# Cross-attention: residual-stream loads moved one tile further ahead, query and key preparation split into separate stages, SP queue work reordered

A Trainium2 kernel in raw Bass, reviewed for correctness before it was run.

## The reference

~~~python
import numpy as np
import jax
import jax.numpy as jnp
def _softmax(x, axis=-1):
    return jax.nn.softmax(x, axis=axis)
def _gelu(x):
    return jax.nn.gelu(x, approximate=True)
def _silu(x):
    return jax.nn.silu(x)
def _sigmoid(x):
    return jax.nn.sigmoid(x)
def _layernorm(x, axis=-1, eps=1e-05):
    m = jnp.mean(x, axis=axis, keepdims=True)
    v = jnp.var(x, axis=axis, keepdims=True)
    return (x - m) / jnp.sqrt(v + eps)
def _scatter_add(tgt, idx, src, axis=0):
    return tgt.at[idx].add(src)
def _segment_sum(src, seg, n):
    return jax.ops.segment_sum(src, seg, n)
kernel_name = 'mk_decoder_preln_d1_seqx_r4_e21386'
def setup_inputs(seed: int=0):
    np.random.seed(seed)
    _w = jnp.asarray
    def _rec_inputs():
        import jax
        import jax.numpy as jnp
        _rk = jax.random.key(seed)
        x = 7.22e-05 + 1 * jax.random.normal(jax.random.fold_in(_rk, 1), (16, 256, 512), jnp.float32)
        _lenS = 256 - jax.random.randint(jax.random.fold_in(_rk, 7), (16,), 0, max(1, 256 // 4) + 1, jnp.int32)
        _lenS2 = 256 - jax.random.randint(jax.random.fold_in(_rk, 8), (16,), 0, max(1, 256 // 4) + 1, jnp.int32)
        _ctx_2048P = jax.random.normal(jax.random.fold_in(_rk, 11), (16, 16, 512), jnp.float32)
        _ctx_2048c = jax.random.dirichlet(jax.random.fold_in(_rk, 511), 0.3 * jnp.ones((16,), jnp.float32), (16, 256))
        _ctx_2048t = jnp.einsum('bsk,bkd->bsd', _ctx_2048c, _ctx_2048P)
        _ctx_2048t = _ctx_2048t * jax.lax.rsqrt(jnp.mean(jnp.square(_ctx_2048t)) + 1e-12) * 0.953939
        ctx_2048 = 4.13588e-05 + 0.999923 * (_ctx_2048t + 0.3 * jax.random.normal(jax.random.fold_in(_rk, 611), (16, 256, 512), jnp.float32))
        return (x, ctx_2048)
    x, ctx_2048 = _rec_inputs()
    def _L0_attn_setup():
        import jax, jax.numpy as jnp
        import numpy as np
        HIDDEN = 512
        NUM_HEADS = 16
        HEAD_DIM = 128
        WINDOW = 256
        ROPE_THETA = 10000.0
        B, L = (1, 1024)
        def _apply_rotary(x, cos, sin):
            d2 = x.shape[-1] // 2
            x1, x2 = (x[..., :d2], x[..., d2:])
            return jnp.concatenate([x1 * cos - x2 * sin, x2 * cos + x1 * sin], axis=-1)
        key = jax.random.key(seed)
        k0, k1, k2, k3, k4 = jax.random.split(key, 5)
        s = 1.0 / np.sqrt(HIDDEN)
        return {'hidden_states': jax.random.normal(k0, (B, L, HIDDEN), dtype=jnp.float32), 'wq': jax.random.normal(k1, (HIDDEN, NUM_HEADS * HEAD_DIM), dtype=jnp.float32) * s, 'wk': jax.random.normal(k2, (HIDDEN, NUM_HEADS * HEAD_DIM), dtype=jnp.float32) * s, 'wv': jax.random.normal(k3, (HIDDEN, NUM_HEADS * HEAD_DIM), dtype=jnp.float32) * s, 'wo': jax.random.normal(k4, (NUM_HEADS * HEAD_DIM, HIDDEN), dtype=jnp.float32) * s}
    _L0_attn_all = _L0_attn_setup()
    _L0_attn_in = {k: v for k, v in _L0_attn_all.items() if k in ('wq', 'wk', 'wv', 'wo')}
    del _L0_attn_all
    def _L0_xattn_setup():
        import jax, jax.numpy as jnp
        import numpy as np
        N_HEAD = 8
        key = jax.random.key(seed)
        k1, k2, k3 = jax.random.split(key, 3)
        B, D, L = (4, 256, 512)
        q = jax.random.normal(k1, (B, D, L), dtype=jnp.float32)
        k = jax.random.normal(k2, (B, D, L), dtype=jnp.float32)
        v = jax.random.normal(k3, (B, D, L), dtype=jnp.float32)
        gamma = jnp.ones((), dtype=jnp.float32)
        return {'q': q, 'k': k, 'v': v, 'gamma': gamma}
    _L0_xattn_all = _L0_xattn_setup()
    _L0_xattn_in = {k: v for k, v in _L0_xattn_all.items() if k in ('gamma',)}
    del _L0_xattn_all
    def _L0_ffn_setup():
        import jax, jax.numpy as jnp
        import numpy as np
        NUM_EXPERTS = 16
        C = 1.0
        key = jax.random.key(seed)
        k1, k2, k3 = jax.random.split(key, 3)
        b, s, h = (4, 512, 512)
        return {'x': jax.random.normal(k1, (b, s, h), dtype=jnp.float32), 'router_w': jax.random.normal(k2, (h, NUM_EXPERTS), dtype=jnp.float32) * 0.02, 'router_b': jnp.zeros((NUM_EXPERTS,), dtype=jnp.float32), 'expert_w': jax.random.normal(k3, (h, h), dtype=jnp.float32) * 0.02, 'expert_b': jnp.zeros((h,), dtype=jnp.float32)}
    _L0_ffn_all = _L0_ffn_setup()
    _L0_ffn_in = {k: v for k, v in _L0_ffn_all.items() if k in ('router_w', 'router_b', 'expert_w', 'expert_b')}
    del _L0_ffn_all
    return {'x': x, 'ctx_2048': ctx_2048, 'L0_attn_wq': _L0_attn_in['wq'], 'L0_attn_wk': _L0_attn_in['wk'], 'L0_attn_wv': _L0_attn_in['wv'], 'L0_attn_wo': _L0_attn_in['wo'], 'L0_xattn_gamma': _L0_xattn_in['gamma'], 'L0_ffn_router_w': _L0_ffn_in['router_w'], 'L0_ffn_router_b': _L0_ffn_in['router_b'], 'L0_ffn_expert_w': _L0_ffn_in['expert_w'], 'L0_ffn_expert_b': _L0_ffn_in['expert_b']}
def reference(x, ctx_2048, L0_attn_wq, L0_attn_wk, L0_attn_wv, L0_attn_wo, L0_xattn_gamma, L0_ffn_router_w, L0_ffn_router_b, L0_ffn_expert_w, L0_ffn_expert_b):
    import jax
    import jax.numpy as jnp
    def _L0_attn_ref(hidden_states, wq, wk, wv, wo):
        import jax, jax.numpy as jnp
        import numpy as np
        HIDDEN = 512
        NUM_HEADS = 16
        HEAD_DIM = 128
        WINDOW = 256
        ROPE_THETA = 10000.0
        B, L = (1, 1024)
        def _apply_rotary(x, cos, sin):
            d2 = x.shape[-1] // 2
            x1, x2 = (x[..., :d2], x[..., d2:])
            return jnp.concatenate([x1 * cos - x2 * sin, x2 * cos + x1 * sin], axis=-1)
        Bsz, Ln, _ = hidden_states.shape
        dtype = hidden_states.dtype
        scale = HEAD_DIM ** (-0.5)
        def split_heads(x):
            return x.reshape(Bsz, Ln, NUM_HEADS, HEAD_DIM).transpose(0, 2, 1, 3)
        q = split_heads(hidden_states @ wq)
        k = split_heads(hidden_states @ wk)
        v = split_heads(hidden_states @ wv)
        inv_freq = 1.0 / ROPE_THETA ** (jnp.arange(0, HEAD_DIM, 2, dtype=jnp.float32) / HEAD_DIM)
        pos = jnp.arange(Ln, dtype=jnp.float32)
        freqs = pos[:, None] * inv_freq[None, :]
        cos = jnp.cos(freqs).astype(dtype)
        sin = jnp.sin(freqs).astype(dtype)
        q = _apply_rotary(q, cos, sin)
        k = _apply_rotary(k, cos, sin)
        q_pos = jnp.arange(Ln)[:, None]
        k_pos = jnp.arange(Ln)[None, :]
        valid = (k_pos > q_pos - WINDOW) & (k_pos <= q_pos)
        neg = jnp.finfo(dtype).min
        attn = jnp.einsum('bhqd,bhkd->bhqk', q, k) * scale
        attn = jnp.where(valid, attn, neg)
        attn = jax.nn.softmax(attn, axis=-1)
        out = jnp.einsum('bhqk,bhkd->bhqd', attn, v)
        out = out.transpose(0, 2, 1, 3).reshape(Bsz, Ln, NUM_HEADS * HEAD_DIM)
        return out @ wo
    def _L0_xattn_ref(q, k, v, gamma):
        import jax, jax.numpy as jnp
        import numpy as np
        N_HEAD = 8
        B, Dq, Lq = q.shape
        Dv, Lk = (v.shape[-2], v.shape[-1])
        h = N_HEAD
        dq = Dq // h
        dv = Dv // h
        qh = q.reshape(B, h, dq, Lq)
        kh = k.reshape(B, h, dq, Lk)
        vh = v.reshape(B, h, dv, Lk)
        scale = 1.0 / jnp.sqrt(jnp.asarray(dq, dtype=q.dtype))
        qk = jnp.einsum('bhdq,bhdl->bhql', qh, kh) * scale
        sm = jax.nn.softmax(qk, axis=-1)
        ret = jnp.einsum('bhql,bhdl->bhdq', sm, vh)
        ret = ret.reshape(B, Dv, Lq)
        return gamma * ret
    def _L0_ffn_ref(x, router_w, router_b, expert_w, expert_b):
        import jax, jax.numpy as jnp
        import numpy as np
        NUM_EXPERTS = 16
        C = 1.0
        b, s, h = x.shape
        bs = b * s
        k = min(int(bs * C / NUM_EXPERTS), bs)
        xf = x.reshape(bs, h)
        logits = xf @ router_w + router_b
        S = jax.nn.softmax(logits, axis=-1)
        G, idx = jax.lax.top_k(S.T, k)
        tokens = xf[idx]
        out = jnp.einsum('ekh,hd->ekd', tokens, expert_w) + expert_b
        weighted = G[..., None] * out
        y = jnp.zeros((bs, h), dtype=x.dtype).at[idx.reshape(-1)].add(weighted.reshape(-1, h))
        return y.reshape(b, s, h)
    x = x + _L0_attn_ref(_layernorm(x, axis=-1), L0_attn_wq, L0_attn_wk, L0_attn_wv, L0_attn_wo)
    x = x + _L0_xattn_ref(_layernorm(x, axis=-1), ctx_2048, ctx_2048, L0_xattn_gamma)
    x = x + _L0_ffn_ref(_layernorm(x, axis=-1), L0_ffn_router_w, L0_ffn_router_b, L0_ffn_expert_w, L0_ffn_expert_b)
    return x
_drawn_inputs = setup_inputs
def setup_inputs(seed=0):
    import zlib
    import numpy as np
    out = dict(_drawn_inputs(seed))
    spreads = {'L0_ffn_router_b': (0.0, 0.8), 'L0_ffn_expert_b': (0.0, 0.68)}
    factors = {}
    for name, (base, spread) in spreads.items():
        noise = np.random.default_rng([zlib.crc32(name.encode()), seed]).standard_normal(out[name].shape)
        drawn = base * np.exp(spread * noise) if base else spread * noise
        out[name] = jnp.asarray(drawn.astype(out[name].dtype))
    for name, factor in factors.items():
        out[name] = (out[name] * factor).astype(out[name].dtype)
    return out
~~~

## The kernel before

This version passed the check below.

Parts that the change does not touch are left out, as marked.

~~~python
import concourse.bass as bass
from concourse import mybir
from contextlib import ExitStack
import numpy as np
F32 = mybir.dt.float32
F32R = mybir.dt.float32r
BF16 = mybir.dt.bfloat16
I32 = mybir.dt.int32
ALU = mybir.AluOpType
ACT = mybir.ActivationFunctionType
AX = mybir.AxisListType
P = 128
B, L, D = 16, 256, 512
TILES = B * L // P
TB = L // P
CB = D // P
H, HD = 16, 128
HG = 4
G = H // HG
GW = HG * HD
NCH = 3 * CB + HG
KBLK = 3
XH, XD = 8, 32
XPT = P // XD
E = 16
TOPK = B * L // E
EPS = 1e-5
MASKED = -3.0e38
SCALE = HD ** -0.5
XSCALE = XD ** -0.5
CH_Q, CH_K, CH_V, CH_O = 0, CB, 2 * CB, 3 * CB
# ... lines 32 to 51 left out
def layer_norm_1(nc, x, w_all, xt, cst, wts):
# ... lines 53 to 56 left out
    with ctx:
        def sb(name, shape, dt):
            return ctx.enter_context(nc.sbuf_tensor(name, shape, dt))
        def sem(name):
            return ctx.enter_context(nc.semaphore(name))
        QUARTERS = 4
# ... lines 63 to 71 left out
        ps = [ctx.enter_context(nc.psum_tensor(f"n1ps{i}", [P, CB, P], F32)) for i in range(2)]
# ... lines 73 to 83 left out
        def _(sp):
            def load_x(i):
                sp.dma_start(x_all[:, i * per:(i + 1) * per, :], xv[:, i * per:(i + 1) * per, :]).then_inc(s_x[i], 16)
            def load_w(b, m):
                src = w_all[0, b] if isinstance(b, int) else w_all[0, bass.ds(b, 1)].rearrange("o p d -> (o p) d")
                sp.dma_start(raw[:, m, :], src).then_inc(s_raw[m], 16)
            load_x(0)
            load_w(0, 0)
            load_w(1, 1)
            for i in range(1, QUARTERS):
                load_x(i)
            def pair(j, more):
                for m in range(2):
# ... lines 97 to 129 left out
        def _(dve):
            def stats(t):
                nc.vector.bn_stats(bn[:, t, :], x_all[:, t, :]).then_inc(s_bn, 1)
            def normed(n):
                if n >= 2:
                    dve.wait_ge(s_tr, n - 1)
# ... lines 136 to 145 left out
            for i in range(QUARTERS):
# ... lines 147 to 152 left out
                rstd_of_all(nc, None, dve, rstd[:, q], tmp[:, :, q], s_var, s_sqrt, s_step, i)
                normed(i * per)
                normed(i * per + 1)
                if i + 1 < QUARTERS:
                    dve.wait_ge(s_x[i + 1], 16)
                for n in range(i * per, (i + 1) * per):
                    if n + 2 < (i + 1) * per:
                        normed(n + 2)
                    if i + 1 < QUARTERS:
                        stats(n + per)
                    rest(n)
        @block.scalar
        def _(act):
            def quarter(i):
                q = slice(0, per) if isinstance(i, int) else bass.ds(i * per, per)
                rstd_of_all(nc, act, None, rstd, tmp[:, :, q], s_var, s_sqrt, s_step, i)
                for k in range(per // 2):
                    b, m = i * (per // 2) + k, k % 2
                    if not (isinstance(b, int) and b < 2):
                        act.wait_ge(s_out[m], 8 * (b - m))
                    for t in range(TB):
# ... lines 174 to 180 left out
        def _(pe):
            pe.wait_ge(s_const, 9)
            def turn(b):
                for t in range(TB):
                    pe.wait_ge(s_xn, 2 * b + t + 1)
                    if not (isinstance(b, int) and b == 0):
                        pe.wait_ge(s_lo, 2 * b + t - 1)
                    for c in range(CB):
# ... lines 189 to 191 left out
def self_attention(nc, x, w_all, rope, xt, x1, mv2, cst, wts):
    ident, identb, mask = cst["ident"], cst["identb"], cst["mask"]
    ctx = ExitStack()
    with ctx:
        def sb(name, shape, dt):
            return ctx.enter_context(nc.sbuf_tensor(name, shape, dt))
        def pb(name):
            return ctx.enter_context(nc.psum_tensor(name, [P, 512], F32))
        def sem(name):
            return ctx.enter_context(nc.semaphore(name))
# ... lines 202 to 219 left out
        PJ = [pb(f"pj{i}") for i in range(3)]
        SC = [pb(f"sc{i}") for i in range(2)]
        TR = pb("tr")
        OB = [pb(f"ob{i}") for i in range(2)]
        s_trig = sem("a_trig")
        s_raw = [sem(f"a_raw{i}") for i in range(4)]
        s_xn = [sem(f"a_xn{i}") for i in range(2)]
        s_xi, s_xo = sem("a_xi"), sem("a_xo")
        s_blk = sem("a_blk")
        s_mul, s_rot = sem("a_mul"), sem("a_rot")
# ... lines 230 to 238 left out
        PAIRS = B // 2
        UNITS = G * PAIRS
        STEPS = UNITS * 2 * HG
        SLOTS = 16
        FRAME = [("V", 0, 0), ("V", 0, 1), ("V", 0, 2), ("V", 0, 3), ("Q", 0, 2), ("K", 0, 2), ("O", -1, 0), ("O", -1, 1),
                 ("Q", 0, 3), ("K", 0, 3), ("O", -1, 2), ("O", -1, 3), ("Q", 1, 0), ("K", 1, 0), ("Q", 1, 1), ("K", 1, 1)]
        FIRST, LAST = -4, SLOTS * UNITS + 12
# ... lines 246 to 262 left out
        def converted(s):
            f, k = s // SLOTS, s % SLOTS
            g = (f + 1) // PAIRS
            if f % PAIRS == PAIRS - 1 and 0 < g < G:
                if k < 4:
                    return [(g, "Q", k)]
# ... lines 269 to 272 left out
            g = f // PAIRS
            if f % PAIRS == 0 and 0 < g < G and k >= 12:
                return [(g, "O", k - 12)]
            return []
# ... lines 277 to 284 left out
        def _(sp):
# ... lines 286 to 294 left out
            def load_xio(u):
                src = xv if u < PAIRS else x1
                for b in range(2):
                    sp.dma_start(xio[:, b, :, :], src[2 * (u % PAIRS) + b]).then_inc(s_xi, 16)
            def store_xio(u):
                sp.wait_ge(s_x1, 4 * u + 4)
# ... lines 301 to 306 left out
            for s in range(0, LAST + 1):
                u, k = s // SLOTS, s % SLOTS
                for part in converted(s):
                    load_raw(*part)
                if k == 10 and u + 2 < UNITS:
                    sp.wait_ge(s_blk, number["K", u, 3] + 1)
                    load_xn(u + 2)
                if k == 12 and 0 < u <= UNITS:
                    store_xio(u - 1)
                    if u < UNITS:
# ... lines 317 to 322 left out
        def _(pool):
# ... lines 324 to 336 left out
            for s in range(FIRST, LAST + 1):
                if s - 1 in at and at[s - 1][0] in "QK":
                    turn_add(*at[s - 1])
                for part in converted(s):
                    w_rest(*part)
        @block.tensor
        def _(pe):
# ... lines 344 to 372 left out
            def out_projection(u, i):
# ... lines 374 to 378 left out
                for h in range(HG):
                    for k, (o, w) in enumerate(((ohi, whi), (ohi, wlo), (olo, whi))):
                        last = nc.tensor.matmul(PJ[n % 3][:, :], o[:, h, tok], w[:, CH_O + h, :],
                                                start=(h == 0 and k == 0), stop=(h == HG - 1 and k == 2))
                last.then_inc(s_blk, 1)
            def scores(a):
# ... lines 385 to 401 left out
            def weigh(a):
                u, h, b = a // 8, a % 8 // 2, a % 2
                pe.wait_ge(s_pte, a + 1)
                pe.wait_ge(s_vev, place["V", u, 2 * b + 1] + 1)
                if b == 0 and a >= 4:
                    pe.wait_ge(s_olo, a // 2 - 1)
                bank, o = OB[h % 2], b * L
# ... lines 409 to 412 left out
            for s in range(FIRST, LAST):
                if s % 2 == 0 and 0 <= s // 2 < STEPS:
                    scores(s // 2)
                if s % 2 and 0 <= (s - 3) // 2 < STEPS:
                    prob_transposes((s - 3) // 2)
                if s % 2 and 0 <= (s - 5) // 2 < STEPS:
                    weigh((s - 5) // 2)
                if s in at:
# ... lines 421 to 425 left out
        ROUND_AT = {12: ((0, 0), (0, 1)), 15: ((0, 2),), 3: ((-1, 3),)}
        REST_AT = {12: ((0, 0),), 13: ((0, 1),), 0: ((-1, 2),), 4: ((-1, 3),)}
        @block.scalar
        def _(act):
            def v_evac(u, i):
                act.wait_ge(s_blk, number["V", u, i] + 1)
                if u >= 2:
# ... lines 433 to 457 left out
            for s in range(0, LAST + 1):
                if s - 1 in at and at[s - 1][0] == "V":
                    v_evac(*at[s - 1][1:])
                for ahead, h in ROUND_AT.get(s % SLOTS, ()):
                    if 0 <= s // SLOTS + ahead < UNITS:
                        o_round(s // SLOTS + ahead, h)
                if s % 2 and 0 <= (s - 3) // 2 < STEPS:
                    pt_evac((s - 3) // 2)
                if s % 2 == 0 and 0 <= s // 2 < STEPS:
                    exps(s // 2)
                for part in converted(s):
                    w_round(*part)
        @block.vector
        def _(dve):
# ... lines 472 to 486 left out
            def residual(u, i):
                dve.wait_ge(s_xi, 32 * (u + 1))
                n = number["O", u, i]
                dve.wait_ge(s_blk, n + 1)
# ... lines 491 to 517 left out
            for s in range(FIRST, LAST + 1):
# ... lines 519 to 524 left out
                for ahead, h in REST_AT.get(s % SLOTS, ()):
                    if 0 <= s // SLOTS + ahead < UNITS:
                        o_rest(s // SLOTS + ahead, h)
                if s % 2 == 0 and 0 <= s // 2 < STEPS:
                    maxima(s // 2)
                if s % 2 and 0 <= (s - 1) // 2 < STEPS:
                    normalise((s - 1) // 2)
            dve.wait_ge(s_bn, 2 * TILES)
def cross_attention(nc, x1, ctx_in, gamma, sq, sk, mv2, mv3, x2, cst):
    ident = cst["ident"]
    ctx = ExitStack()
    with ctx:
        def sb(name, shape, dt):
            return ctx.enter_context(nc.sbuf_tensor(name, shape, dt))
        def pb(name):
            return ctx.enter_context(nc.psum_tensor(name, [P, 512], F32))
        def sem(name):
            return ctx.enter_context(nc.semaphore(name))
        PARTS = 3
        KS = PARTS * XD
        KM = KS + 2
        AHEAD = 6
        RING = 5
        STACKS = 3
        STEPS = CB * TILES
        gam = sb("gam", [P, 1], F32)
        tmp = sb("rs_tmp2", [P, 2, TILES], F32)
        rstd = sb("rstd2", [P, TILES], F32)
        shift = sb("shift2", [P, TILES], F32)
        cin = sb("cin", [P, 4, D], F32)
        xn = sb("xn2", [P, D], F32)
        qp = sb("qp", [P, 2, D], F32R)
        kp = sb("kp", [P, 2, D], F32R)
        qst = [sb(f"qst{i}", [P, XPT, D], F32R) for i in range(STACKS)]
        kst = [sb(f"kst{i}", [P, XPT, D], F32R) for i in range(STACKS)]
        vt = sb("vt", [P, 2, CB, P], F32)
        prt = [sb(f"xprt{i}", [P, XPT, D], F32) for i in range(RING)]
        nmx = sb("xnmx", [P, 2, XPT * CB], F32)
        mhi = sb("xmhi", [XPT * CB, P], F32R)
        mlo = sb("xmlo", [XPT * CB, P], F32R)
        ones = sb("xones", [P, XD], F32)
        rq = sb("xrq", [P, CB * XPT], F32)
        rrep = sb("xrrep", [P, CB, P], F32)
        osb = [sb(f"xosb{i}", [P, D], F32) for i in range(2)]
        ssb = sb("xssb", [P, D], F32)
        onm = sb("xonm", [P, D], F32)
        bn = sb("bn3", [P, 6], F32)
        SC = [pb(f"xsc{i}") for i in range(2)]
        ST = [pb(f"xst{i}") for i in range(2)]
        MX = pb("xmx")
        OB = pb("xob")
        SU = pb("xsu")
        VB = pb("xvb")
        s_shift = sem("x_shift")
        s_gam, s_var, s_sqrt, s_step = sem("x_gam"), sem("x_var"), sem("x_sqrt"), sem("x_step")
        s_xi = [sem(f"x_xi{i}") for i in range(4)]
        s_ci = [sem(f"x_ci{i}") for i in range(4)]
        s_qn, s_qhi, s_qlo = sem("x_qn"), sem("x_qhi"), sem("x_qlo")
        s_khi, s_klo = sem("x_khi"), sem("x_klo")
        s_qw, s_kw = sem("x_qw"), sem("x_kw")
        s_st = [sem(f"x_st{i}") for i in range(STACKS)]
        s_row = [sem(f"x_row{i}") for i in range(STACKS)]
        s_ones = sem("x_ones")
        s_sc, s_mx = sem("x_sc"), sem("x_mx")
        s_mt, s_mhi, s_mlo = sem("x_mt"), sem("x_mhi"), sem("x_mlo")
        s_vt, s_vte = sem("x_vt"), sem("x_vte")
        s_ts, s_exp = sem("x_ts"), sem("x_exp")
        s_pv, s_add, s_su = sem("x_pv"), sem("x_add"), sem("x_su")
        s_oe, s_se = sem("x_oe"), sem("x_se")
        s_sq, s_ri, s_rr, s_rt = sem("x_sq"), sem("x_ri"), sem("x_rr"), sem("x_rt")
        s_on, s_x2, s_bn = sem("x_on"), sem("x_x2"), sem("x_bn")
        block = ctx.enter_context(nc.Block())
        cv = ctx_in.rearrange("b (t p) d -> (b t) p d", p=P)
        x1v = x1.rearrange("b p t d -> b t p d")
        FIRST, LAST = -4 * CB, CB * (TILES + 2) + 3
        def tile(n):
            return 0 <= n < TILES
        @block.sync
        def _(sp):
            sp.dma_start(gam[:, :], gamma.rearrange("(a b) -> a b", a=1).broadcast_to([P, 1])).then_inc(s_gam, 16)
            def load(m):
                if m >= 4:
                    sp.wait_ge(s_vt, m - 3)
                    sp.wait_ge(s_klo, m - 3)
                sp.dma_start(x2[:, m, :], x1v[m // 2, m % 2]).then_inc(s_xi[m % 4], 16)
                sp.dma_start(cin[:, m % 4, :], cv[m]).then_inc(s_ci[m % 4], 16)
            def write_parts(m):
                sp.wait_ge(s_qlo, m + 1)
                sp.dma_start(sq[m % 2].rearrange("h p d -> p h d"), qp[:, :, :].bitcast(F32)).then_inc(s_qw, 16)
                sp.wait_ge(s_klo, m + 1)
                sp.dma_start(sk[m % 2].rearrange("h p d -> p h d"), kp[:, :, :].bitcast(F32)).then_inc(s_kw, 16)
            def read_stacks(m):
                sp.wait_ge(s_qw, 16 * m + 16)
                sp.wait_ge(s_kw, 16 * m + 16)
                if m >= STACKS:
                    sp.wait_ge(s_ts, 16 * (m - STACKS) + 16)
                qv = sq[m % 2].rearrange("h (j r) d -> h r j d", j=XPT)
                kv = sk[m % 2].rearrange("h (j r) d -> h r j d", j=XPT)
                for c in range(PARTS):
                    rows = slice(XD * c, XD * (c + 1))
                    sp.dma_start(qst[m % STACKS][rows, :, :].bitcast(F32), qv[c // 2]).then_inc(s_st[m % STACKS], 16)
                    sp.dma_start(kst[m % STACKS][rows, :, :].bitcast(F32), kv[c % 2]).then_inc(s_st[m % STACKS], 16)
            def max_rows(m):
                for k, (part, here) in enumerate(((mhi, s_mhi), (mlo, s_mlo))):
                    sp.wait_ge(here, m + 1)
                    row = qst[m % STACKS][KS + k:KS + k + 1, :, :].rearrange("o h (q n) -> o (h q) n", n=P)
                    sp.dma_start(row.bitcast(F32), part[:, :].bitcast(F32)).then_inc(s_row[m % STACKS], 16)
            for m in range(4):
                load(m)
            for n in range(-3, TILES):
                if tile(n + 2):
                    read_stacks(n + 2)
                if tile(n + 1):
                    max_rows(n + 1)
                if tile(n + 3):
                    write_parts(n + 3)
                if n >= 0 and tile(n + 4):
                    load(n + 4)
        @block.gpsimd
        def _(pool):
            def split(m):
                pool.wait_ge(s_qhi, m + 1)
                nc.gpsimd.tensor_tensor(qp[:, 1, :], xn[:, :], qp[:, 0, :].bitcast(F32),
                                        ALU.subtract).then_inc(s_qlo, 1)
                pool.wait_ge(s_khi, m + 1)
                nc.gpsimd.tensor_tensor(kp[:, 1, :], cin[:, m % 4, :], kp[:, 0, :].bitcast(F32),
                                        ALU.subtract).then_inc(s_klo, 1)
            def pair_sum(n, k):
                s = CB * n + 2 * k
                a, b = prt[s % RING], prt[(s + 1) % RING]
                pool.wait_ge(s_pv, s + 1)
                for h in range(XPT):
                    pool.wait_ge(s_exp, 4 * (s + 1) + h + 1)
                    nc.gpsimd.tensor_tensor(a[:, h, :], a[:, h, :], b[:, h, :], ALU.add).then_inc(s_add, 1)
            def residual(n):
                pool.wait_ge(s_on, n + 1)
                nc.gpsimd.tensor_tensor(x2[:, n, :], onm[:, :], x2[:, n, :], ALU.add).then_inc(s_x2, 1)
            for i in range(STACKS):
                nc.gpsimd.memset(kst[i][KS:KM, :, :].bitcast(F32), 1.0).then_inc(s_ones, 1)
                pool.wait_ge(s_ones, i + 1)
            nc.gpsimd.memset(ones[:, :], 1.0).then_inc(s_ones, 1)
            for n in range(-3, TILES + 2):
                if tile(n - 1):
                    pair_sum(n - 1, 1)
                if tile(n + 3):
                    split(n + 3)
                if tile(n):
                    pair_sum(n, 0)
                if tile(n - 2):
                    residual(n - 2)
        @block.tensor
        def _(pe):
            def scores(g, q):
                m, h = g // CB, g % CB
                if h == 0 and q == 0:
                    pe.wait_ge(s_st[m % STACKS], 16 * 2 * PARTS * (m // STACKS + 1))
                if 4 * g + q >= 2:
                    pe.wait_ge(s_mx, 4 * g + q - 1)
                nc.tensor.matmul(SC[q % 2][:, :], qst[m % STACKS][0:KS, h, q * P:(q + 1) * P],
                                 kst[m % STACKS][0:KS, h, :], start=True, stop=True).then_inc(s_sc, 1)
            def transposed_scores(s, h):
                n, c = s // CB, s % CB
                if c == 0 and h == 0:
                    pe.wait_ge(s_row[n % STACKS], 32 * (n // STACKS + 1))
                if 4 * s + h >= 2:
                    pe.wait_ge(s_exp, 4 * s + h - 1)
                nc.tensor.matmul(ST[h % 2][:, :], kst[n % STACKS][0:KM, h, c * P:(c + 1) * P],
                                 qst[n % STACKS][0:KM, h, :], start=True, stop=True).then_inc(s_ts, 1)
            def weigh(s):
                n, c = s // CB, s % CB
                pe.wait_ge(s_exp, 4 * s + 4)
                pe.wait_ge(s_vte, n + 1)
                if c == 0:
                    pe.wait_ge(s_oe, n)
                for h in range(XPT):
                    rows = slice(XD * h, XD * (h + 1))
                    last = nc.tensor.matmul(OB[rows, :], vt[:, n % 2, c, rows], prt[s % RING][:, h, :],
                                            start=(c == 0), stop=(c == CB - 1))
                last.then_inc(s_pv, 1)
            def sums(n, k):
                pe.wait_ge(s_add, XPT * (2 * n + k + 1))
                if k == 0:
                    pe.wait_ge(s_se, n)
                for h in range(XPT):
                    rows = slice(XD * h, XD * (h + 1))
                    last = nc.tensor.matmul(SU[rows, :], ones[:, :], prt[(CB * n + 2 * k) % RING][:, h, :],
                                            start=(k == 0), stop=(k == 1))
                last.then_inc(s_su, 1)
            def values(n):
                pe.wait_ge(s_ci[n % 4], 16 * (n // 4 + 1))
                if n >= 2:
                    pe.wait_ge(s_ri, n - 1)
                for c in range(CB):
                    last = nc.tensor.transpose(VB[:, c * P:(c + 1) * P], cin[:, n % 4, c * P:(c + 1) * P], ident[:, :])
                last.then_inc(s_vt, 1)
            def max_transposes(n):
                pe.wait_ge(s_mx, 16 * n + 16)
                pe.wait_ge(s_mlo, n)
                nc.tensor.transpose(MX[0:XPT * CB, 0:P], nmx[:, n % 2, :], ident[:, :]).then_inc(s_mt, 1)
            def sums_by_query(n):
                pe.wait_ge(s_se, n + 1)
                pe.wait_ge(s_vte, min(n + 2, TILES))
                pe.wait_ge(s_on, n)
                for q in range(CB):
                    last = nc.tensor.matmul(VB[:, q * XPT:(q + 1) * XPT], ssb[:, q * P:(q + 1) * P], ident[:, 0:P:XD],
                                            start=True, stop=True)
                last.then_inc(s_sq, 1)
            def inverses(n):
                pe.wait_ge(s_rr, n + 1)
                pe.wait_ge(s_vte, min(n + 3, TILES))
                for q in range(CB):
                    last = nc.tensor.transpose(VB[:, q * P:(q + 1) * P], rrep[:, q, :], ident[:, :])
                last.then_inc(s_rt, 1)
            def middle(n, c):
                if c == 0:
                    if tile(n - 1):
                        sums(n - 1, 0)
                    if tile(n):
                        values(n)
                if c == 1 and tile(n - 2):
                    inverses(n - 2)
                if c == 2:
                    if tile(n - 1):
                        sums(n - 1, 1)
                    if tile(n + 1):
                        max_transposes(n + 1)
                if c == 3 and tile(n - 1):
                    sums_by_query(n - 1)
            pe.wait_ge(s_ones, STACKS + 1)
            for s in range(FIRST, LAST):
                for i in range(XPT):
                    if 0 <= s + AHEAD < STEPS:
                        scores(s + AHEAD, i)
                    if 0 <= s < STEPS:
                        transposed_scores(s, i)
                    if i == 1:
                        middle(s // CB, s % CB)
                if 0 <= s - 1 < STEPS:
                    weigh(s - 1)
        @block.scalar
        def _(act):
            rstd_of_all(nc, act, None, rstd, tmp, s_var, s_sqrt, s_step, scale=XSCALE)
            act.wait_ge(s_gam, 16)
            act.wait_ge(s_shift, 1)
            def normed(m):
                act.wait_ge(s_xi[m % 4], 16 * (m // 4 + 1))
                act.wait_ge(s_qlo, m)
                nc.scalar.activation(xn[:, :], x2[:, m, :], ACT.Identity, scale=rstd[:, m:m + 1],
                                     bias=shift[:, m:m + 1]).then_inc(s_qn, 1)
            def q_round(m):
                act.wait_ge(s_qn, m + 1)
                act.wait_ge(s_qw, 16 * m)
                nc.scalar.activation(qp[:, 0, :], xn[:, :], ACT.Copy).then_inc(s_qhi, 1)
            def k_round(m):
                act.wait_ge(s_ci[m % 4], 16 * (m // 4 + 1))
                act.wait_ge(s_kw, 16 * m)
                nc.scalar.activation(kp[:, 0, :], cin[:, m % 4, :], ACT.Copy).then_inc(s_khi, 1)
            def exps(s, h):
                act.wait_ge(s_ts, 4 * s + h + 1)
                if h == 0 and s >= RING:
                    old = s - RING
                    act.wait_ge(s_pv, old + 1)
                    if old % 2 == 0:
                        act.wait_ge(s_su, old // 2 + 1)
                    else:
                        act.wait_ge(s_add, XPT * (old // 2 + 1))
                nc.scalar.activation(prt[s % RING][:, h, :], ST[h % 2][:, :], ACT.Exp).then_inc(s_exp, 1)
            def v_evac(n):
                act.wait_ge(s_vt, n + 1)
                if n >= 2:
                    act.wait_ge(s_pv, CB * (n - 1))
                nc.scalar.activation(vt[:, n % 2, :, :].rearrange("p c n -> p (c n)"), VB[:, :],
                                     ACT.Copy).then_inc(s_vte, 1)
            def output_evac(n):
                act.wait_ge(s_pv, CB * n + CB)
                if n >= 2:
                    act.wait_ge(s_on, n - 1)
                nc.scalar.activation(osb[n % 2][:, :], OB[:, :], ACT.Copy).then_inc(s_oe, 1)
            def sums_evac(n):
                act.wait_ge(s_su, 2 * n + 2)
                act.wait_ge(s_sq, n)
                nc.scalar.activation(ssb[:, :], SU[:, :], ACT.Copy).then_inc(s_se, 1)
            def max_round(n):
                act.wait_ge(s_mt, n + 1)
                if n >= 1:
                    act.wait_ge(s_row[(n - 1) % STACKS], 32 * ((n - 1) // STACKS + 1))
                nc.scalar.activation(mhi[:, :], MX[0:XPT * CB, 0:P], ACT.Copy).then_inc(s_mhi, 1)
            def repeat(n):
                act.wait_ge(s_ri, n + 1)
                act.wait_ge(s_rt, n)
                nc.scalar.activation(rrep[:, :, :].rearrange("p q (h r) -> p (q h) r", r=XD),
                                     rq[:, :].unsqueeze(2).broadcast_to([P, CB * XPT, XD]), ACT.Copy,
                                     scale=gam[:, 0:1]).then_inc(s_rr, 1)
            WORK = {(0, 1): ((repeat, -2),), (0, 2): ((v_evac, 0),), (0, 3): ((normed, 3),), (1, 0): ((output_evac, -1),), (1, 1): ((q_round, 3),),
                    (1, 2): ((k_round, 3),), (2, 2): ((max_round, 1),), (2, 3): ((sums_evac, -1),)}
            for s in range(FIRST, LAST):
                n, c = s // CB, s % CB
                for h in range(XPT):
                    if 0 <= s < STEPS:
                        exps(s, h)
                    for do, d in WORK.get((c, h), ()):
                        if tile(n + d):
                            do(n + d)
        @block.vector
        def _(dve):
            nc.vector.tensor_scalar(tmp[:, 0, :], mv2[:, :, 1], EPS, None, ALU.add).then_inc(s_var, 1)
            dve.wait_ge(s_var, 1)
            rstd_of_all(nc, None, dve, rstd[:, :], tmp, s_var, s_sqrt, s_step, scale=XSCALE)
            nc.vector.scalar_tensor_tensor(shift[:, :], mv2[:, :, 0], -1.0, rstd[:, :], ALU.mult, ALU.mult).then_inc(s_shift, 1)
            def maximum(g, q):
                m, h = g // CB, g % CB
                dve.wait_ge(s_sc, 4 * g + q + 1)
                if h == 0 and q == 0 and m >= 2:
                    dve.wait_ge(s_mt, m - 1)
                k = CB * h + q
                nc.vector.tensor_reduce(nmx[:, m % 2, k:k + 1], SC[q % 2][:, :], AX.X, ALU.max,
                                        negate=True).then_inc(s_mx, 1)
            def max_rest(n):
                dve.wait_ge(s_mhi, n + 1)
                nc.vector.tensor_tensor(mlo[:, :], MX[0:XPT * CB, 0:P], mhi[:, :].bitcast(F32),
                                        ALU.subtract).then_inc(s_mlo, 1)
            def one_over_sums(n):
                dve.wait_ge(s_sq, n + 1)
                dve.wait_ge(s_rr, n)
                nc.vector.reciprocal(rq[:, :], VB[:, 0:CB * XPT]).then_inc(s_ri, 1)
            def output(n):
                dve.wait_ge(s_rt, n + 1)
                dve.wait_ge(s_x2, n)
                nc.vector.tensor_tensor(onm[:, :], osb[n % 2][:, :], VB[:, :], ALU.mult).then_inc(s_on, 1)
            def statistics(n):
                dve.wait_ge(s_x2, n + 1)
                dve.wait_ge(s_bn, 2 * n)
                nc.vector.bn_stats(bn[:, :], x2[:, n, :]).then_inc(s_bn, 1)
            def mean_and_variance(n):
                dve.wait_ge(s_bn, 2 * n + 1)
                nc.vector.bn_aggr(mv3[:, n, :], bn[:, :]).then_inc(s_bn, 1)
            WORK = {(0, 1): ((statistics, -3),), (0, 2): ((mean_and_variance, -3),), (2, 0): ((output, -2),),
                    (2, 2): ((max_rest, 1),), (3, 3): ((one_over_sums, -1),)}
            for s in range(FIRST, LAST):
                n, c = s // CB, s % CB
                for q in range(XPT):
                    if 0 <= s + AHEAD < STEPS:
                        maximum(s + AHEAD, q)
                    for do, d in WORK.get((c, q), ()):
                        if tile(n + d):
                            do(n + d)
            dve.wait_ge(s_bn, 2 * TILES)
def expert_mix(nc, router_w, router_b, expert_w, expert_b, mv3, x2, out, cst):
    ident, tri, ones = cst["ident"], cst["tri"], cst["ones"]
    ctx = ExitStack()
    with ctx:
        def sb(name, shape, dt):
            return ctx.enter_context(nc.sbuf_tensor(name, shape, dt))
        def pb(name):
            return ctx.enter_context(nc.psum_tensor(name, [P, 512], F32))
        def sem(name):
            return ctx.enter_context(nc.semaphore(name))
        TE = TILES * E
        BITS = 30
        PER = TE // 4
        z = sb("z", [P, TILES, D], F32)
        ew = sb("ew", [P, CB, D], F32)
        ewp = [sb(f"ewp{i}", [P, CB, D], F32R) for i in range(2)]
        rw = sb("rw", [P, CB, E], F32)
        rwp = [sb(f"rwp{i}", [P, CB, E], F32R) for i in range(2)]
        eb = sb("eb", [P, D], F32)
        rb = sb("rb", [P, E], F32)
        tmp = sb("rs_tmp3", [P, 2, TILES], F32)
        rstd = sb("rstd3", [P, TILES], F32)
        xn = sb("xn3", [P, 2, D], F32)
        xp = [sb(f"xp{i}", [P, 2, CB * P], F32R) for i in range(2)]
        prob = sb("prob", [P, TILES, E], F32)
        rmax = sb("rmax", [P, TILES], F32)
        rinv = sb("rinv3", [P, TILES], F32)
# ... lines 899 to 910 left out
        TR = [pb(f"f_tr{i}") for i in range(2)]
        ZB = [pb(f"f_z{i}") for i in range(2)]
        LB = pb("f_l")
        CN = pb("f_cn")
# ... lines 915 to 960 left out
        def _(pe):
# ... lines 962 to 970 left out
            def transposes(n, t):
                pe.wait_ge(s_xn, n + 1)
                if not (isinstance(n, int) and n < 2):
                    pe.wait_ge(s_lo, n - 1)
                    pe.wait_ge(s_keep, n - 1)
# ... lines 976 to 1005 left out
        def _(act):
# ... lines 1007 to 1009 left out
            rstd_of_all(nc, act, None, rstd, tmp, s_var, s_sqrt, s_step)
            def split(n, t, more2):
                act.wait_ge(s_tr, n + 1)
                if not (isinstance(n, int) and n < 2):
                    act.wait_ge(s_lg, n - 1)
                nc.scalar.activation(xp[t][:, 0, :], TR[t][:, :], ACT.Copy).then_inc(s_hi, 1)
                act.wait_ge(s_lo, n + 1)
                nc.scalar.activation(z[:, at(n), :].rearrange("p o d -> p (o d)"), TR[t][:, :],
                                     ACT.Copy).then_inc(s_keep, 1)
            lookahead(act, lambda t: None, split)
            act.wait_ge(s_soft, 3)
            nc.scalar.activation(flat(prob[:, :, :]), flat(prob[:, :, :]), ACT.Exp).then_inc(s_exp, 1)
# ... lines 1022 to 1052 left out
        def _(dve):
# ... lines 1054 to 1061 left out
            dve.wait_ge(s_b, 32)
            def normed(n, t):
                if not (isinstance(n, int) and n < 2):
                    dve.wait_ge(s_tr, n - 1)
                nc.vector.tensor_scalar(xn[:, t, :], x2[:, at(n), :].rearrange("p o d -> p (o d)"), mv3[:, at(n), 0],
                                        rstd[:, at(n)], ALU.subtract, ALU.mult).then_inc(s_xn, 1)
            def rest(n, t, more2):
                if more2:
                    normed(n + 2, t)
                dve.wait_ge(s_hi, n + 1)
                nc.vector.tensor_tensor(xp[t][:, 1, :], TR[t][:, :], xp[t][:, 0, :].bitcast(F32),
                                        ALU.subtract).then_inc(s_lo, 1)
            lookahead(dve, lambda t: normed(t, t), rest)
            def by_tile(ap):
                return ap.unsqueeze(2).broadcast_to([P, TILES, E])
# ... lines 1077 to 1095 left out
            STEPS = 5
# ... lines 1097 to 1144 left out
            with dve.Fori(0, TILES) as n:
                nc.vector.scalar_tensor_tensor(col(z, n), col(z, n), coef[:, bass.ds(n, 1)], col(x2, n), ALU.mult,
                                               ALU.add).then_inc(s_out, 1)
def decoder_layer(nc, x, ctx_in, w_all, gamma, router_w, router_b, expert_w, expert_b, rope, out):
    xt = nc.dram_tensor("xt_scratch", [B, P, 2, CB, L], F32).ap()
    x1 = nc.dram_tensor("x1_scratch", [B, P, TB, D], F32).ap()
    sq = nc.dram_tensor("sq_scratch", [2, 2, P, D], F32).ap()
    sk = nc.dram_tensor("sk_scratch", [2, 2, P, D], F32).ap()
    ctx = ExitStack()
    with ctx:
        def sb(name, shape, dt):
            return ctx.enter_context(nc.sbuf_tensor(name, shape, dt))
# ... lines 1157 to 1160 left out
        with ExitStack() as weights:
            def wb(name, shape, dt):
                return weights.enter_context(nc.sbuf_tensor(name, shape, dt))
            def sem(name):
                return weights.enter_context(nc.semaphore(name))
# ... lines 1166 to 1169 left out
            self_attention(nc, x, w_all, rope, xt, x1, mv2, cst, wts)
        x2 = sb("x2", [P, TILES, D], F32)
        cross_attention(nc, x1, ctx_in, gamma, sq, sk, mv2, mv3, x2, cst)
        expert_mix(nc, router_w, router_b, expert_w, expert_b, mv3, x2, out, cst)
def rope_table():
    inv = (1.0 / np.power(np.float32(10000.0), np.arange(0, HD, 2, dtype=np.float32) / np.float32(HD))).astype(np.float32)
# ... lines 1176 to 1179 left out
def kernel(**inputs):
# ... lines 1181 to 1195 left out
    for name, a in feeds.items():
        a = _np.ascontiguousarray(a)
        arrays[f"in_{name}_dram"] = a
        args[name] = nc.dram_tensor(f"in_{name}_dram", a.shape, _mybir.dt.from_np(a.dtype), kind="ExternalInput").ap()
    out = nc.dram_tensor("out_0_dram", (B, L, D), _mybir.dt.float32, kind="ExternalOutput").ap()
# ... lines 1201 to 1204 left out
~~~

## The change

The change lets the query side of cross-attention run a tile earlier than the key side, so rounding, splitting and writing the query parts no longer delays the transposed-score pipeline. Loads of `x2` and `cin` become separate functions, with `x2` fetched up to five tiles ahead and paced by `s_qn`. On the SP queue, part writes and loads now come before `max_rows`, so ScalarE gets `s_qw` earlier. The `WORK` table and the Pool loop move to match.

~~~diff
--- before.py
+++ after.py
@@ -601,17 +601,19 @@
             return 0 <= n < TILES
         @block.sync
         def _(sp):
             sp.dma_start(gam[:, :], gamma.rearrange("(a b) -> a b", a=1).broadcast_to([P, 1])).then_inc(s_gam, 16)
-            def load(m):
+            def load_x(m):
+                sp.dma_start(x2[:, m, :], x1v[m // 2, m % 2]).then_inc(s_xi[m % 4], 16)
+            def load_context(m):
                 if m >= 4:
                     sp.wait_ge(s_vt, m - 3)
                     sp.wait_ge(s_klo, m - 3)
-                sp.dma_start(x2[:, m, :], x1v[m // 2, m % 2]).then_inc(s_xi[m % 4], 16)
                 sp.dma_start(cin[:, m % 4, :], cv[m]).then_inc(s_ci[m % 4], 16)
-            def write_parts(m):
+            def write_queries(m):
                 sp.wait_ge(s_qlo, m + 1)
                 sp.dma_start(sq[m % 2].rearrange("h p d -> p h d"), qp[:, :, :].bitcast(F32)).then_inc(s_qw, 16)
+            def write_keys(m):
                 sp.wait_ge(s_klo, m + 1)
                 sp.dma_start(sk[m % 2].rearrange("h p d -> p h d"), kp[:, :, :].bitcast(F32)).then_inc(s_kw, 16)
             def read_stacks(m):
                 sp.wait_ge(s_qw, 16 * m + 16)
@@ -629,24 +631,31 @@
                     sp.wait_ge(here, m + 1)
                     row = qst[m % STACKS][KS + k:KS + k + 1, :, :].rearrange("o h (q n) -> o (h q) n", n=P)
                     sp.dma_start(row.bitcast(F32), part[:, :].bitcast(F32)).then_inc(s_row[m % STACKS], 16)
             for m in range(4):
-                load(m)
+                load_x(m)
+                load_context(m)
+            load_x(4)
             for n in range(-3, TILES):
                 if tile(n + 2):
                     read_stacks(n + 2)
+                if tile(n + 3):
+                    write_queries(n + 3)
+                    write_keys(n + 3)
+                if n >= 0 and tile(n + 4):
+                    load_context(n + 4)
+                if n >= 0 and tile(n + 5):
+                    sp.wait_ge(s_qn, n + 2)
+                    load_x(n + 5)
                 if tile(n + 1):
                     max_rows(n + 1)
-                if tile(n + 3):
-                    write_parts(n + 3)
-                if n >= 0 and tile(n + 4):
-                    load(n + 4)
         @block.gpsimd
         def _(pool):
-            def split(m):
+            def q_rest(m):
                 pool.wait_ge(s_qhi, m + 1)
                 nc.gpsimd.tensor_tensor(qp[:, 1, :], xn[:, :], qp[:, 0, :].bitcast(F32),
                                         ALU.subtract).then_inc(s_qlo, 1)
+            def k_rest(m):
                 pool.wait_ge(s_khi, m + 1)
                 nc.gpsimd.tensor_tensor(kp[:, 1, :], cin[:, m % 4, :], kp[:, 0, :].bitcast(F32),
                                         ALU.subtract).then_inc(s_klo, 1)
             def pair_sum(n, k):
@@ -662,17 +671,19 @@
             for i in range(STACKS):
                 nc.gpsimd.memset(kst[i][KS:KM, :, :].bitcast(F32), 1.0).then_inc(s_ones, 1)
                 pool.wait_ge(s_ones, i + 1)
             nc.gpsimd.memset(ones[:, :], 1.0).then_inc(s_ones, 1)
-            for n in range(-3, TILES + 2):
+            for n in range(-4, TILES + 2):
                 if tile(n - 1):
                     pair_sum(n - 1, 1)
                 if tile(n + 3):
-                    split(n + 3)
+                    k_rest(n + 3)
                 if tile(n):
                     pair_sum(n, 0)
                 if tile(n - 2):
                     residual(n - 2)
+                if tile(n + 4):
+                    q_rest(n + 4)
         @block.tensor
         def _(pe):
             def scores(g, q):
                 m, h = g // CB, g % CB
@@ -814,10 +825,10 @@
                 act.wait_ge(s_rt, n)
                 nc.scalar.activation(rrep[:, :, :].rearrange("p q (h r) -> p (q h) r", r=XD),
                                      rq[:, :].unsqueeze(2).broadcast_to([P, CB * XPT, XD]), ACT.Copy,
                                      scale=gam[:, 0:1]).then_inc(s_rr, 1)
-            WORK = {(0, 1): ((repeat, -2),), (0, 2): ((v_evac, 0),), (0, 3): ((normed, 3),), (1, 0): ((output_evac, -1),), (1, 1): ((q_round, 3),),
-                    (1, 2): ((k_round, 3),), (2, 2): ((max_round, 1),), (2, 3): ((sums_evac, -1),)}
+            WORK = {(0, 0): ((k_round, 3),), (0, 1): ((repeat, -2),), (0, 2): ((v_evac, 0),), (1, 0): ((output_evac, -1),),
+                    (1, 1): ((normed, 4),), (1, 3): ((q_round, 4),), (2, 2): ((max_round, 1),), (2, 3): ((sums_evac, -1),)}
             for s in range(FIRST, LAST):
                 n, c = s // CB, s % CB
                 for h in range(XPT):
                     if 0 <= s < STEPS:
~~~

## The check

The check is the build for the chip, then a run in the instruction-level simulator with its race detector on. The run must end, and the outputs must be finite and agree with the reference within bounds. The ways it can end:

A. it passes
B. a data race: two accesses to the same memory (SBUF, PSUM or DRAM) that nothing orders, a PSUM bank conflict among them
C. a semaphore race: a wait that different increments can meet, or an increment or clear that is not ordered with a wait and can change what the wait sees
D. deadlock or hang: instructions wait on each other for ever, whether the build finds the cycle, the simulator stops, or the run times out
E. NaN or inf turns up in an output or on the way
F. wrong values: finite, but they differ from the reference by more than the check allows
G. a read of memory that was never written or still holds another tile's data, or an access out of bounds
H. the build refuses the kernel: no space, an operand or instruction that the hardware rules do not allow, or a check of the builder such as low-precision accumulation
I. the chip stops the program with an error

## The review, before the run

**`s_xi`, least trusted.** There are four semaphores, indexed `m % 4`. ScalarE waits `act.wait_ge(s_xi[m % 4], 16 * (m // 4 + 1))` in `normed(m)`. This is sound only if load m is issued after the wait for tile m-4 has passed, or after load m-4 itself is known complete.
- In the loop, `load_x(n + 5)` follows `sp.wait_ge(s_qn, n + 2)`. For m = n+5 that means `normed(m-4)` has finished, which is exactly the required order.
- The prologue issues loads 0 to 3 and then `load_x(4)` with no wait at all. `load_x(0)` and `load_x(4)` both add 16 to `s_xi[0]` and can be in flight together.
- `normed(0)` waits for 16, which a mixture of the two DMAs' increments can meet. The Trainium skill's DMA page warns of this case: engines finish independently, and two in-flight DMAs sharing a semaphore can satisfy a wait early.
- The old `load(4)` waited for `s_klo >= 1`. Pool reached that only after `s_qhi`, hence after `normed(0)`. The missing equivalent is `s_qn >= 1` before `load_x(4)`.
- The destination slices of `x2` differ, so only the semaphore is shared.

**`sq`/`sk`, second suspicion.** DRAM has two slots, and write m reuses the slot that `read_stacks(m-2)` reads.
- Formerly `max_rows(m-2)` came before the write and proved that the scores of that tile had consumed `s_st`. Now the write precedes it.
- For m >= 3, SP has already passed `max_rows(m-3)`. DVE reaches `max_rest(m-3)` only after the first maxima of tile m-2 (`AHEAD` is 6), so `s_mlo` proves `read_stacks(m-2)` landed.
- For m = 2 there is no earlier `max_rows`. `write_queries(2)` and `write_keys(2)` at n = -1 need only `s_qlo >= 3` and `s_klo >= 3`, and neither chain touches PE.
- `read_stacks(1)` waits for write 1, not for the reads of stack 0. No semaphore orders reading `sq[0]`/`sk[0]` against overwriting them, except the common queue, which the DMA page does not accept as ordering. This would be a DRAM race, later in the run than `normed(0)`.

**Deadlock.** Traced n = -3 to 2.
- `q_round(3)` needs `s_qw >= 48`. `write_queries(2)` is issued before SP blocks in `max_rows(0)`, so `max_round(0)` can follow.
- `k_round(3)` follows `exps(0,0)`, which needs `max_rows(0)`, already issued.
- `read_stacks(3)` needs `s_ts >= 16`, which needs tile 0 rows, stacks up to 2 and, through `q_round(4)`, `write_queries(3)`, all issued earlier.
- Pool `q_rest(4)` follows `pair_sum(0,0)`, which needs `weigh(0)` and `exps(1,3)`. No cycle was found.

**Other state.**
- `xn`: `normed(m)` waits `s_qlo >= m`, so both readers are done. Safe.
- `qp`: `q_round(m)` waits `s_qw >= 16m`; `q_rest` follows `s_qhi`. Safe.
- `kp`: `k_round(m)` waits `s_kw >= 16m`. Safe.
- `cin`: `load_context(m)` waits `s_vt` and `s_klo` at m-3, covering PE, ScalarE and Pool. This also protects `s_ci`.
- `qst`/`kst`: reuse is behind `s_ts`; the `max_rows` rows follow `read_stacks` of the same tile.
- `mhi`/`mlo`: still behind `s_row`.
- PSUM banks and matmul groups are unchanged.

**Counts.** ScalarE starts at n = -4 (`FIRST` = -16), so `normed(n+4)` and `q_round(n+4)` cover 0 to 31. Pool starts at -4 and covers `q_rest` 0 to 31. `k_round` and `k_rest` keep n+3. `load_x` covers 0 to 4 and then 5 to 31; the largest `s_qn` wait is 28 of 32.

**Shapes, dtypes, numerics.** Operands and operations are unchanged, so nothing new for the build or for accuracy.

The `s_xi[0]` conflict comes first in time, at ScalarE's first tile.

Chances: A 11%, B 20%, C 63%, D 2%, E 1%, F 1%, G 1%, H 1%, I 0%.

Forecast: C

## The result

The version failed with a semaphore race.

~~~text
SemaphoreRace: SP (I-20323) increments semaphore 150:x_xi0 from 16 to 32 and is not ordered after Activation (I-25752)'s wait for it >= 16, which can be met by SP (I-20315) (incremented it to 16) and also by this update: on hardware the wait may pass after either.
~~~

## The repair

A later version passed the same check. Against the failing version:

~~~diff
--- before.py
+++ after.py
@@ -571,19 +571,19 @@
         bn = sb("bn3", [P, 6], F32)
         SC = [pb(f"xsc{i}") for i in range(2)]
         ST = [pb(f"xst{i}") for i in range(2)]
         MX = pb("xmx")
         OB = pb("xob")
         SU = pb("xsu")
         VB = pb("xvb")
         s_shift = sem("x_shift")
         s_gam, s_var, s_sqrt, s_step = sem("x_gam"), sem("x_var"), sem("x_sqrt"), sem("x_step")
-        s_xi = [sem(f"x_xi{i}") for i in range(4)]
+        s_xi = [sem(f"x_xi{i}") for i in range(6)]
         s_ci = [sem(f"x_ci{i}") for i in range(4)]
         s_qn, s_qhi, s_qlo = sem("x_qn"), sem("x_qhi"), sem("x_qlo")
         s_khi, s_klo = sem("x_khi"), sem("x_klo")
         s_qw, s_kw = sem("x_qw"), sem("x_kw")
         s_st = [sem(f"x_st{i}") for i in range(STACKS)]
         s_row = [sem(f"x_row{i}") for i in range(STACKS)]
         s_ones = sem("x_ones")
         s_sc, s_mx = sem("x_sc"), sem("x_mx")
         s_mt, s_mhi, s_mlo = sem("x_mt"), sem("x_mhi"), sem("x_mlo")
@@ -597,19 +597,19 @@
         cv = ctx_in.rearrange("b (t p) d -> (b t) p d", p=P)
         x1v = x1.rearrange("b p t d -> b t p d")
         FIRST, LAST = -4 * CB, CB * (TILES + 2) + 3
         def tile(n):
             return 0 <= n < TILES
         @block.sync
         def _(sp):
             sp.dma_start(gam[:, :], gamma.rearrange("(a b) -> a b", a=1).broadcast_to([P, 1])).then_inc(s_gam, 16)
             def load_x(m):
-                sp.dma_start(x2[:, m, :], x1v[m // 2, m % 2]).then_inc(s_xi[m % 4], 16)
+                sp.dma_start(x2[:, m, :], x1v[m // 2, m % 2]).then_inc(s_xi[m % 6], 16)
             def load_context(m):
                 if m >= 4:
                     sp.wait_ge(s_vt, m - 3)
                     sp.wait_ge(s_klo, m - 3)
                 sp.dma_start(cin[:, m % 4, :], cv[m]).then_inc(s_ci[m % 4], 16)
             def write_queries(m):
                 sp.wait_ge(s_qlo, m + 1)
                 sp.dma_start(sq[m % 2].rearrange("h p d -> p h d"), qp[:, :, :].bitcast(F32)).then_inc(s_qw, 16)
             def write_keys(m):
@@ -772,19 +772,19 @@
                         middle(s // CB, s % CB)
                 if 0 <= s - 1 < STEPS:
                     weigh(s - 1)
         @block.scalar
         def _(act):
             rstd_of_all(nc, act, None, rstd, tmp, s_var, s_sqrt, s_step, scale=XSCALE)
             act.wait_ge(s_gam, 16)
             act.wait_ge(s_shift, 1)
             def normed(m):
-                act.wait_ge(s_xi[m % 4], 16 * (m // 4 + 1))
+                act.wait_ge(s_xi[m % 6], 16 * (m // 6 + 1))
                 act.wait_ge(s_qlo, m)
                 nc.scalar.activation(xn[:, :], x2[:, m, :], ACT.Identity, scale=rstd[:, m:m + 1],
                                      bias=shift[:, m:m + 1]).then_inc(s_qn, 1)
             def q_round(m):
                 act.wait_ge(s_qn, m + 1)
                 act.wait_ge(s_qw, 16 * m)
                 nc.scalar.activation(qp[:, 0, :], xn[:, :], ACT.Copy).then_inc(s_qhi, 1)
             def k_round(m):
                 act.wait_ge(s_ci[m % 4], 16 * (m // 4 + 1))
~~~

## Which parts matter

Each of these was run through the same check:

- only the part of the repair at lines 580 to 580 (from `s_xi = [sem(f"x_xi{i}") for i in range(4)]`) of the failing version: failed with a semaphore race, as before
- only the part of the repair at lines 606 to 606 (from `sp.dma_start(x2[:, m, :], x1v[m // 2, m % 2]).then_inc(s_xi[m % 4], 16`) of the failing version: was refused by the build ("IndexError: list index out of range /   line 1183, in decoder_layer: cross_attention(nc, x1, ctx_in, gamma, sq, sk, mv2, mv3, x2, cst) /   line 602, in cross_attention: @block.sync")
- only the part of the repair at lines 781 to 781 (from `act.wait_ge(s_xi[m % 4], 16 * (m // 4 + 1))`) of the failing version: was refused by the build ("IndexError: list index out of range /   line 1183, in decoder_layer: cross_attention(nc, x1, ctx_in, gamma, sq, sk, mv2, mv3, x2, cst) /   line 775, in cross_attention: @block.scalar")
- the repair without its part at lines 580 to 580 (from `s_xi = [sem(f"x_xi{i}") for i in range(4)]`) of the failing version: was refused by the build ("IndexError: list index out of range /   line 1183, in decoder_layer: cross_attention(nc, x1, ctx_in, gamma, sq, sk, mv2, mv3, x2, cst) /   line 602, in cross_attention: @block.sync")
- the repair without its part at lines 606 to 606 (from `sp.dma_start(x2[:, m, :], x1v[m // 2, m % 2]).then_inc(s_xi[m % 4], 16`) of the failing version: failed with a semaphore race, as before
- the repair without its part at lines 781 to 781 (from `act.wait_ge(s_xi[m % 4], 16 * (m // 4 + 1))`) of the failing version: deadlocked ("DeadlockException: Deadlock detected! / simulate(): machine quiescent with 26 timeline(s) still parked — deadlock: /   core 0 I-20374: parked on SemWait { wait: SyncWait { sync_type: semaphore, id: 177, ant_name: Some("x_mhi"), wait_mode: sem_ge_imm, wait_value: Some(2), wait_reg: None }, receive_overhead_ns: 0 }")

## Why

**The fault.** Two loads that can be in flight together add to one semaphore, and one wait cannot tell them apart.

`load_x(m)` increments `s_xi[m % 4]` by 16. `normed(m)` waits `act.wait_ge(s_xi[m % 4], 16 * (m // 4 + 1))`. Loads 0 and 4 share `s_xi[0]`, and `normed(0)` waits there for 16.

The scheme relies on `load_x(4)` coming after `normed(0)` has passed its wait. The new prologue issues loads 0 to 3 with their contexts and then a bare `load_x(4)`. `load_context` waits only `if m >= 4:`, so nothing holds SP between the two loads.

**The message.** SP's order from `load_x(0)` is x0, c0, x1, c1, x2, c2, x3, c3, x4, so `load_x(4)` is the eighth DMA after `load_x(0)`. That matches I-20315 and I-20323. The first takes `x_xi0` to 16 and the second takes it from 16 to 32. Activation's wait for 16 is `normed(0)`'s.

**Why the version before passed.** `load(4)` sat in the loop behind `sp.wait_ge(s_klo, m - 3)`, which is `s_klo >= 1`. In the old Pool `split(0)`, the `s_klo` increment came after the wait on `s_qhi`. ScalarE gave `s_qhi` in `q_round(0)`, which follows `normed(0)`. The new loop has its own guard, `sp.wait_ge(s_qn, n + 2)`. For m = n + 5 it means that `normed(m-4)` has finished, so loads from 5 on were ordered even with four semaphores. Only the prologue load was not.

**The repair.** It has three parts and needs all of them: six semaphores, `m % 6` in `load_x`, and `m % 6` with `m // 6` in `normed`.
- Loads 0 to 4 now use five different semaphores, and load 5 a sixth.
- Load m reuses the semaphore of load m-6, whose `normed` is older than the `normed(m-4)` that the loop guard already requires.

This orders every increment against its wait, so it is a cure and not a way of silencing the check.

**What the partial runs show.**
- The longer list alone changes nothing: the same race.
- Either `m % 6` with a list of four is an index error at build.
- Without the change in `load_x`, loads 0 and 4 still share `s_xi[0]`: the same race.
- Without the change in `normed`, the run deadlocks. `normed(4)` then waits for `s_xi[0]` to reach 32, which needs `load_x(6)`. On ScalarE, `normed(4)` (n = 0, entry `(1, 1)`) comes before `max_round(1)` (n = 0, entry `(2, 2)`). On SP, `max_rows(1)` at n = 0 comes before `load_x(6)` at n = 1. SP waits for `s_mhi >= 2` from `max_round(1)`, and ScalarE waits for the load behind SP's wait. The printed parked wait is on `x_mhi` for 2; ScalarE's own parked wait is not printed, so that half comes from the code.

**Not settled.** Two smaller repairs look sufficient from the code: `sp.wait_ge(s_qn, 1)` before `load_x(4)`, or five semaphores. Both are not run. The wait would hold SP's queue, which the six semaphores avoid. The other reordered lines are unchanged in the passing version, so this check has no complaint about them.

## On a chip

It could do harm: the Trainium skill's DMA page says that a DMA's 16 engines finish independently and that two DMAs in flight on one semaphore can satisfy a wait early, with stale reads observed on trn2. Here `normed(0)` could then normalise a part of `x2[:, 0, :]` that has not landed. How often load 4's increments would overtake load 0's, seven DMAs standing between them, is not shown.

## The review in hindsight

The review was right. The deciding step was to apply the reuse rule to the prologue as well as to the loop: "This is sound only if load m is issued after the wait for tile m-4 has passed", followed by "`load_x(4)` with no wait at all". It also found the old order that had been lost, `s_klo >= 1`.

The second suspicion has a real flaw. The review said of `sq[0]`/`sk[0]` at m = 2 that nothing orders read against write "except the common queue, which the DMA page does not accept as ordering", and called it a DRAM race. The passing version keeps those lines unchanged, so the check did not object.

The review left out a link. `q_round(2)` waits `act.wait_ge(s_qw, 16 * m)`, that is 32, so `write_queries(1)` has completed, and SP issues that write after `read_stacks(0)`. `k_round(2)` does the same for the keys. The same page says that when a later descriptor on one engine's queue completes, an earlier one has finished reading, and finished reading is all that an overwrite needs. That holds engine by engine, so the later write must run on each engine that the read uses; by the page's rule for choosing engines, the outer sizes here, 128 for the write and 32 for the read, give both all 16. Whether the check passes for this reason is not shown.

## What to carry to other kernels

When loads are moved further ahead, recount how many can be outstanding at once, the prologue included, and compare that with the number of semaphores they rotate over. For each load, find the line that proves the wait on that semaphore's previous use has passed; a wait dropped from a split function may have been the only proof. When a rotation changes, change the list, the increment's index and the wait's index and value together: here every partial change raced, was refused by the build or deadlocked.
